# A change to a kernel

A Trainium2 kernel in raw Bass for eight cores. Each change is traced through the code before it is run; then its result is given, and at the end why.

## The inputs

From the reference program:

~~~python
kernel_name = 'mk_macaron_d1_jaxref_4096_92d49c'
def setup_inputs(seed: int = 0):
    np.random.seed(seed)
    _w = jnp.asarray
    def _L0_attn_setup():
        import jax, jax.numpy as jnp
        import numpy as np
        BH = 32
        BW = 32
        key = jax.random.key(seed)
        k1, k2, k3, k4 = jax.random.split(key, 4)
        B, S, K, N = (2, 2048, 4096, 4096)
        data = jax.random.normal(k1, (B, S, K), dtype=jnp.float32)
        weight = jax.random.normal(k2, (N, K), dtype=jnp.float32) * 0.02
        bias = jax.random.normal(k3, (N,), dtype=jnp.float32) * 0.02
        Nb, Kb = (N // BH, K // BW)
        block_on = jax.random.uniform(k4, (Nb, Kb)) < 0.3
        mask = jnp.repeat(jnp.repeat(block_on, BH, axis=0), BW, axis=1).astype(jnp.int32)
        return {'data': data, 'mask': mask, 'weight': weight, 'bias': bias}
    _L0_attn_in = _L0_attn_setup()
    def _L0_ffn_setup():
        import jax, jax.numpy as jnp
        import numpy as np
        HIDDEN = 4096
        INTER = 11008
        B, S = (4, 2048)
        def _qlinear(x, w_int8, scale):
            w = w_int8.astype(jnp.float32) * scale[:, None]
            return jnp.einsum('bsh,oh->bso', x, w)
        key = jax.random.key(seed)
        kx, kg, ku, kd, ksg, ksu, ksd = jax.random.split(key, 7)
        x = jax.random.normal(kx, (B, S, HIDDEN), dtype=jnp.float32)
        w_gate = jax.random.randint(kg, (INTER, HIDDEN), -128, 128, dtype=jnp.int32).astype(jnp.int8)
        w_up = jax.random.randint(ku, (INTER, HIDDEN), -128, 128, dtype=jnp.int32).astype(jnp.int8)
        w_down = jax.random.randint(kd, (HIDDEN, INTER), -128, 128, dtype=jnp.int32).astype(jnp.int8)
        s_gate = jax.random.uniform(ksg, (INTER,), dtype=jnp.float32, minval=0.5, maxval=1.5) * 0.01
        s_up = jax.random.uniform(ksu, (INTER,), dtype=jnp.float32, minval=0.5, maxval=1.5) * 0.01
        s_down = jax.random.uniform(ksd, (HIDDEN,), dtype=jnp.float32, minval=0.5, maxval=1.5) * 0.01
        return {'x': x, 'w_gate': w_gate, 's_gate': s_gate, 'w_up': w_up, 's_up': s_up, 'w_down': w_down, 's_down': s_down}
    _L0_ffn_in = _L0_ffn_setup()
    _d = {
        "L0_attn_data": _L0_attn_in["data"],
        "L0_attn_mask": _L0_attn_in["mask"],
        "L0_attn_weight": _L0_attn_in["weight"],
        "L0_attn_bias": _L0_attn_in["bias"],
        "L0_ffn_w_gate": _L0_ffn_in["w_gate"],
        "L0_ffn_s_gate": _L0_ffn_in["s_gate"],
        "L0_ffn_w_up": _L0_ffn_in["w_up"],
        "L0_ffn_s_up": _L0_ffn_in["s_up"],
        "L0_ffn_w_down": _L0_ffn_in["w_down"],
        "L0_ffn_s_down": _L0_ffn_in["s_down"],
    }
    _x0 = _d["L0_attn_data"]
    _d["L0_attn_data"] = jax.random.normal(jax.random.fold_in(jax.random.key(seed), 1), (2, 4096, 4096), dtype=_x0.dtype)
    del _x0
    return _d
~~~

## The kernel

This version passes the check below. Parts that the changes do not touch are left out, as marked.

~~~python
import contextlib
import numpy as np
import concourse.bass as bass
import concourse.mybir as mybir
from concourse.bass_utils import run_bass_kernel_spmd
F32 = mybir.dt.float32
F16 = mybir.dt.float16
BF16 = mybir.dt.bfloat16
I8 = mybir.dt.int8
I32 = mybir.dt.int32
U8 = mybir.dt.uint8
ALU = mybir.AluOpType
# ... lines 13 to 15 left out
D = 4096
TOK = 1024
TH = 512
NP = 43
NQ = 16
CHUNKS = [(0, 15), (15, 29), (29, 43)]
# ... lines 22 to 27 stand in the diff
ORD_STD = (JP4, JP1, JP6, JP5, JP7, JP2, JP3)
ORD_LATE = (JP1, JP2, JP6, JP5, JP7, JP3, JP4)
XREG = 16384
PLACE = (0, 2, 3, 4, 5, 6, 1)
WOFF = 7 * XREG
WPAR = 7 * 4096
TOFF = WOFF + 2 * WPAR
# ... lines 35 to 39 left out
        self.k, self.kind, self.idx, self.grp = k, kind, idx, grp
# ... lines 41 to 45 left out
        self.f, self.kind, self.idx, self.chunk, self.n = f, kind, idx, chunk, n
        self.mode = mode
        self.order = ORD_LATE if mode == "late" else ORD_STD
        self.units = []
        self.first = self.last = False
        self.stats = kind == "d" and f == 0 and chunk == len(CHUNKS) - 1
        self.gp = f * NP + idx if kind == "gu" else None
        self.gs = f * (NP - 1) + idx - 1 if kind == "gu" else None
        self.dn = None
        self.banks = ((4, 5, 6), (7, 0, 1)) if mode == "late" else ((0, 1, 2), (3, 4, 5))
def make_groups():
    groups = []
# ... lines 58 to 62 left out
        for c, (p0, p1) in enumerate(CHUNKS):
# ... lines 64 to 77 left out
def build_nc():
    nc = bass.Bass("TRN2", target_bir_lowering=False)
    x_in = nc.dram_tensor("x", [TOK, D], F32, kind="ExternalInput").ap()
    xt_in = nc.dram_tensor("xt", [32, 2, 128, TH], F32, kind="ExternalInput").ap()
    wg = nc.dram_tensor("wg", [NP, 4, 128, 2048], I8, kind="ExternalInput").ap()
    wu = nc.dram_tensor("wu", [NP, 4, 128, 2048], I8, kind="ExternalInput").ap()
    wd = [nc.dram_tensor(f"wd{c}", [NQ, 4, 128, (p1 - p0) * 128], I8,
                         kind="ExternalInput").ap()
          for c, (p0, p1) in enumerate(CHUNKS)]
    wa = nc.dram_tensor("wa", [32, 128, 4096], F32, kind="ExternalInput").ap()
    mask = nc.dram_tensor("mask", [D, D], I32, kind="ExternalInput").ap()
    sgv_d = nc.dram_tensor("sgv", [128, 86], F32, kind="ExternalInput").ap()
    suv_d = nc.dram_tensor("suv", [128, 86], F32, kind="ExternalInput").ap()
    sdv_d = nc.dram_tensor("sdv", [128, 32], F32, kind="ExternalInput").ap()
    bia_d = nc.dram_tensor("bia", [128, 32], F32, kind="ExternalInput").ap()
    idf_d = nc.dram_tensor("idf", [128, 128], F32, kind="ExternalInput").ap()
    idh_d = nc.dram_tensor("idh", [128, 128], F16, kind="ExternalInput").ap()
    onef_d = nc.dram_tensor("onef", [128, 128], F32, kind="ExternalInput").ap()
    ind4_d = nc.dram_tensor("ind4", [128, 4], F32, kind="ExternalInput").ap()
# ... lines 97 to 102 stand in the diff
    base = nc.lookup_mloc(arena_h).addr
    def sb(name, shape, dtype, off):
        return nc.alloc_sbuf_tensor_at(name, shape, dtype, offset=base + off)
    def wslot(par, s):
        return WOFF + par * WPAR + s * 4096
# ... lines 108 to 118 left out
    RT = [sb(f"RT{i}", [128, TH], F32, TOFF + 20480 + 2048 * i) for i in range(NRT)]
# ... lines 120 to 126 left out
    AT = [sb(f"AT{i}", [128, TH], F32, TOFF + 8192 + 2048 * i) for i in range(8)]
    SQA = [sb(f"SQA{i}", [128, TH], F32, wslot(0, 5) + 2048 * i) for i in range(2)]
    RL = {2: [sb(f"RLA{i}", [128, 2 * TH], F32, wslot(0, s))
              for i, s in enumerate((6, 0, 1, 2))],
          3: [sb(f"RLB{i}", [128, 2 * TH], F32, wslot(p, s))
              for i, (p, s) in enumerate(((0, 1), (0, 2), (1, 1), (1, 2)))]}
    SGP = [S5C[1], S4C[1], U2[1], U3[1]]
# ... lines 134 to 142 stand in the diff
        co[0] += nbytes
        return t
    SGV = const("SGV", [128, 86], F32, 352)
    SUV = const("SUV", [128, 86], F32, 352)
    SDV = const("SDV", [128, 32], F32, 128)
    BIA = const("BIA", [128, 32], F32, 128)
    IDF = const("IDF", [128, 128], F32, 512)
    IDH = const("IDH", [128, 128], F16, 256)
    ONEF = const("ONEF", [128, 128], F32, 512)
    IND4 = const("IND4", [128, 4], F32, 32)
    PART = [const(f"PART{i}", [128, 128], F32, 512) for i in range(2)]
    BMT = const("BMT", [128, 128], BF16, 256)
    ST6 = const("ST6", [128, 48], F32, 192)
    MV = const("MV", [128, 16], F32, 64)
    SD1 = const("SD1", [128, 8], F32, 32)
    RS1 = const("RS1", [128, 8], F32, 32)
# ... lines 159 to 164 left out
    def region(r):
        return XALL[:, PLACE[r] * 8192:(PLACE[r] + 1) * 8192]
# ... lines 167 to 171 left out
    groups = make_groups()
    NG = len(groups)
    PERF = NG // 2
    units = [u for g in groups for u in g.units]
    KF = len(units) // 2
# ... lines 177 to 191 left out
    RTILES = [(0, 1, 0), (0, 1, 1), (1, 1, 0), (1, 1, 1),
              (0, 0, 0), (1, 0, 0), (0, 0, 1), (1, 0, 1)]
    NSEQ = 8 * 48
    def r_tile(s):
        role, row, h = RTILES[s % 8]
        return row * 16 + 2 * ((s // 8) % 8) + role, h
# ... lines 198 to 219 stand in the diff
        if g.f or g.kind == "d" or g.idx < 2:
            return []
        lo = PERG * (g.idx - 2)
        return list(range(lo, min(lo + PERG, 256)))
    st = contextlib.ExitStack()
    with st:
        PS = [st.enter_context(nc.psum_tensor(f"PS{i}", [128, 512], F32))
              for i in range(8)]
        def sem(name):
# ... lines 229 to 240 stand in the diff
        r_st = [sem(f"r_st{i}") for i in range(NRT)]
# ... lines 242 to 247 stand in the diff
        pe_tr = sem("pe_tr")
        pe_msk = sem("pe_msk")
        pe_stat = sem("pe_stat")
        pe_at = [sem(f"pe_at{h}") for h in range(2)]
# ... lines 252 to 272 left out
        dv_s = [sem(f"dv_s{i}") for i in range(4)]
# ... lines 274 to 281 left out
        dv_r = sem("dv_r")
# ... lines 283 to 285 left out
        dv_bmt = sem("dv_bmt")
        dv_var = sem("dv_var")
# ... lines 288 to 297 stand in the diff
            return 16 * (u.k // 2 + 1)
        def pool_prog(g):
            def plain_load(f, r):
                if f == 1:
                    g.wait_ge(pe_at[1], 30 - 2 * r)
                src = (wg, wu)[r][0]
                for q in range(4):
                    g.dma_start(WPL[r][q][:], src[q]).then_inc(wp_ld[r], 16)
            def w_load(u, quad):
# ... lines 307 to 309 left out
                else:
                    src = (wg if u.kind == "g" else wu)[u.idx]
                old = u.k - 2
                if old >= 0:
                    g.wait_ge(pe_j[(JP1, JP2, JP7, JP4)[quad]], old + 1)
                    if quad == 0:
                        g.wait_ge(dv_s[2], old + 1)
                    if quad == 1:
                        g.wait_ge(dv_s[3], old + 1)
                    if quad == 3:
# ... lines 320 to 353 stand in the diff
            def mask_load(m):
# ... lines 355 to 360 stand in the diff
                                          cq * 512:(cq + 1) * 512]).then_inc(m_ld, 16)
            def spill(grp):
                sy.wait_ge(dv_ht, grp.gp + 1)
                dst = bass.AP(hsp.tensor, hsp.offset + grp.idx * TH,
                              [[NP * TH, 128], [128 * NP * TH, 7], [1, TH]])
# ... lines 366 to 378 stand in the diff
                    if 128 <= s - NRT < 192:
                        sy.wait_ge(ac_sq, s - NRT - 127)
                        sy.wait_ge(dv_as, s - NRT - 127)
                dk, h = r_tile(s)
                src = xt_in if s < 64 else rbuf
                sy.dma_start(RT[s % NRT][:], src[dk][h]).then_inc(r_ld[s % NRT], 16)
            def r_store(s):
                sy.wait_ge(dv_r, s + 1)
                dk, h = r_tile(s)
                dst = out_d if s >= NSEQ - 64 else rbuf
                sy.dma_start(dst[dk][h], RT[s % NRT][:]).then_inc(r_st[s % NRT], 16)
            def ln_load(ln, i):
                s = LNB[ln] * 32 + i
                h, dk = i // 16, 2 * (i % 16)
                if i >= 4:
                    sy.wait_ge(dv_ap, s - 3)
                elif ln == 2:
# ... lines 396 to 402 stand in the diff
                        sy.wait_ge(r_st[q % NRT], 16 * (q // NRT + 1))
                    else:
                        sy.wait_ge(at_st[2 * (d % 4) + h], 16 * (d // 4 + 1))
                r = rbuf[dk][h]
                b = RL[ln][i % 4][:]
                sy.dma_start(
                    bass.AP(b.tensor, b.offset, [b.ap[0], [TH, 2], [1, TH]]),
                    bass.AP(r.tensor, r.offset, [[TH, 128], [2 * 128 * TH, 2], [1, TH]])
                ).then_inc(l_ld[i % 4], 16)
            def at_load(nt, h):
                if nt >= 4:
                    e = EVI[nt - 4, h]
                    sy.wait_ge(at_st[2 * (nt % 4) + h], 16 * (nt // 4))
                    sy.wait_ge(dv_as, 64 + e + 1)
                    sy.wait_ge(ac_sq, 64 + e + 1)
                sy.dma_start(AT[2 * (nt % 4) + h][:], rbuf[nt][h]).then_inc(
                    at_ld[2 * (nt % 4) + h], 16)
            def at_store(nt, h):
                sy.wait_ge(dv_at, EVI[nt, h] + 1)
                sy.dma_start(rbuf[nt][h], AT[2 * (nt % 4) + h][:]).then_inc(
                    at_st[2 * (nt % 4) + h], 16)
            def ffn(f):
# ... lines 425 to 438 stand in the diff
                    if grp.first and grp.chunk == 0:
# ... lines 440 to 474 stand in the diff
            for i in range(NRT):
                sy.wait_ge(r_st[i], 16 * len(range(i, 192, NRT)))
            sy.wait_ge(dv_as, 64)
            sy.wait_ge(ac_sq, 64)
            for nt in range(4):
                for h in range(2):
# ... lines 481 to 503 stand in the diff
            ffn(1)
            for i in range(NRT):
                sy.wait_ge(r_st[i], 16 * len(range(i, NSEQ, NRT)))
        block.sync(sync_prog)
        def pe_prog(t):
# ... lines 509 to 514 left out
            t.matmul(PS[6][:, 0:2], ONEF[0:1, :], SRW[:], start=True, stop=True).then_inc(
                pe_scl, 1)
# ... lines 517 to 522 stand in the diff
                    for j in range(8):
                        dk = gq * 8 + j
                        ins = t.transpose(pb[:, j * 128:(j + 1) * 128],
                                          XNH[i % 2][:, dk * 128:(dk + 1) * 128], IDH[:])
# ... lines 527 to 633 left out
                    due = [m // 8 for m in pieces(grp) if m % 8 == 7]
# ... lines 635 to 641 stand in the diff
                        ins.then_inc(pe_at[h], 1)
# ... lines 643 to 649 left out
                transposes(4 + i)
# ... lines 651 to 676 stand in the diff
                t.wait_ge(wp_ld[r], 128)
            t.wait_ge(dv_at, 64)
# ... lines 679 to 683 left out
                        stat(3, 1)
# ... lines 685 to 690 stand in the diff
                             AF.Sqrt).then_inc(ac_sd, 1)
# ... lines 692 to 698 stand in the diff
                h, tb = XORDER[i]
                for gq in range(4):
                    s.wait_ge(pe_tr, 4 * i + gq + 1)
# ... lines 702 to 704 left out
                    dst = bass.AP(b.tensor, b.offset + PLACE[breg(dk, h)] * 8192
# ... lines 706 to 718 left out
            def square(s_, src, dst):
                if s_ % 64 >= 2:
                    s.wait_ge(dv_aq, s_ - 1)
                s.activation(dst, src, AF.Square).then_inc(ac_sq, 1)
            def ln_std(ln, h):
                n = 2 * LNB[ln] + h
                s.wait_ge(pe_stat, 2 * n + 1)
                s.activation(RSTD[h][:], PS[STATB[ln][h][0]][:], AF.Square).then_inc(
                    ac_msq, 1)
                s.activation(MEAN[h][:], PS[STATB[ln][h][0]][:], AF.Copy).then_inc(
                    ac_mean, 1)
                s.wait_ge(dv_var, 2 * n + 2)
                s.activation(RSTD[h][:], RSTD[h][:], AF.Sqrt).then_inc(ac_std, 1)
# ... lines 732 to 735 left out
            def late(grp):
# ... lines 737 to 751 left out
                s.wait_ge(dv_c12, ua.k + 1)
# ... lines 753 to 760 stand in the diff
                    else:
                        s.wait_ge(dv_r, 8 * prev.dn + 3)
# ... lines 763 to 773 stand in the diff
                    else:
                        s.wait_ge(dv_r, 8 * prev.dn + 4)
# ... lines 776 to 805 stand in the diff
            norm(2)
# ... lines 807 to 818 left out
# ... lines 819 to 825 stand in the diff
            ln_std(3, 1)
            ffn(1)
        block.scalar(act_prog)
        def dve_prog(v):
# ... lines 830 to 848 left out
            v.tensor_scalar(SUV[:], SUV[:], SAL[:, 1:2], 2.0 ** -25, ALU.mult,
                            ALU.mult).then_inc(dv_scl, 1)
            v.tensor_scalar(SDV[:], SDV[:], SAL[:, 0:1], 2.0 ** 24, ALU.mult,
                            ALU.mult).then_inc(dv_scl, 1)
            for i in range(8):
# ... lines 854 to 863 stand in the diff
                v.wait_ge(dv_st6, 2 * i + 1)
                v.bn_aggr(MV[:, 2 * i:2 * i + 2], ST6[:]).then_inc(dv_st6, 1)
                v.wait_ge(dv_st6, 2 * i + 2)
                v.tensor_scalar_add(MV[:, e], MV[:, e], EPS).then_inc(dv_eps, 1)
                v.wait_ge(ac_sd, i + 1)
                v.reciprocal(RS1[:, c], SD1[:, c]).then_inc(dv_scl, 1)
# ... lines 870 to 875 stand in the diff
                n = u.n * 128
                w = WSL[u.par]
                if u.k >= 2:
                    v.wait_ge(pe_j[JP5], u.k - 1)
# ... lines 880 to 937 left out
            def c12(u):
                v.wait_ge(pe_j[JP3], u.k + 1)
                v.wait_ge(dv_u2, u.k + 1)
                v.tensor_tensor(U2[u.role][:], bank(u, 2)[:], U2[u.role][:],
                                ALU.add).then_inc(dv_c12, 1)
# ... lines 943 to 1006 left out
            def add_sum(ln, n, h, first, src, ready, cnt):
                acc = {2: AC2, 3: AC3}[ln][0][h]
                v.wait_ge(ready, cnt)
                if first:
                    v.tensor_scalar_mul(acc[:], src[:], 1.0).then_inc(dv_as, 1)
                else:
                    v.wait_ge(dv_as, n)
                    v.tensor_tensor(acc[:], src[:], acc[:], ALU.add).then_inc(dv_as, 1)
            def add_sq(ln, n, h, first, src):
                acc = {2: AC2, 3: AC3}[ln][1][h]
                v.wait_ge(ac_sq, n + 1)
                if first:
                    v.tensor_scalar_mul(acc[:], src[:], 1.0).then_inc(dv_aq, 1)
                else:
                    v.wait_ge(dv_aq, n)
                    v.tensor_tensor(acc[:], src[:], acc[:], ALU.add).then_inc(dv_aq, 1)
# ... lines 1023 to 1031 stand in the diff
                            mask_piece(todo.pop(0))
# ... lines 1033 to 1041 stand in the diff
                    c22(ua)
# ... lines 1043 to 1053 left out
                    c12(ua)
                    c12(ub)
                    hidden(ub, 7)
# ... lines 1057 to 1065 stand in the diff
                    c21(u)
                    r_add(u, t)
                    if grp.stats and t:
                        down_sq(grp, t - 1)
                    c22(u)
# ... lines 1071 to 1078 stand in the diff
                r_add(ub, 5)
                if grp.stats:
                    down_sq(grp, 4)
                    down_sq(grp, 5)
                if nxt is not None:
                    for u in nxt.units:
# ... lines 1085 to 1097 stand in the diff
                u2(ub)
# ... lines 1099 to 1126 left out
            def ln_apply(ln, i):
# ... lines 1128 to 1139 left out
                v.tensor_tensor(both, both, wide(MEAN[h]), ALU.subtract).then_inc(dv_sub, 1)
                v.wait_ge(dv_sub, s + 1)
# ... lines 1142 to 1151 stand in the diff
                    bass.AP(b.tensor, b.offset + nt * 4,
                            [b.ap[0], [128, 32], [1, 4], [0, 32]]),
                    ALU.mult).then_inc(dv_wtm, 1)
            def attended(e):
                nt, h = EV[e]
                at = AT[2 * (nt % 4) + h]
                v.wait_ge(pe_at[h], nt + 1)
# ... lines 1159 to 1165 stand in the diff
            def x_all(r):
                return region(r)[:, 0:8192]
# ... lines 1168 to 1173 left out
            def t4(f):
# ... lines 1175 to 1177 left out
                v.tensor_tensor(x_all(6), x_all(3), x_all(1),
                                ALU.subtract).then_inc(dv_t4, 1)
            def ffn(f):
                gs = groups[f * PERF:(f + 1) * PERF]
                late(gs[1], gs[2])
# ... lines 1183 to 1189 stand in the diff
                                               ALU.is_gt).then_inc(dv_bmt, 1)
            late_units = groups[1].units
# ... lines 1192 to 1208 left out
            hidden_sums(0)
# ... lines 1210 to 1257 stand in the diff
                if i == 20:
# ... lines 1259 to 1288 left out
    wa = np.ascontiguousarray(np.asarray(L0_attn_weight, dtype=np.float32)
                              .reshape(32, 128, 32, 128).transpose(0, 3, 2, 1)
                              ).reshape(32, 128, D)
# ... lines 1292 to 1322 left out
~~~

## The check

Each version is built for the chip and then run in the instruction-level simulator with its race detector on. The run must end, and the outputs must be finite and agree with the reference within bounds. A version can fail by a data race, a semaphore race, a deadlock, NaN or inf, wrong values, a read of memory that it has not written, or a refusal by the build. The simulator fills memory that was never written with NaN and refuses most reads of bytes that still belong to an earlier tile.

## Change 1, to the kernel above

~~~diff
--- before.py
+++ after.py
@@ -22,6 +22,10 @@
 EPS = 1e-5
 NAT = 32
 NRT = 5
+NPRE = 7
+NAW = 9
+NF = 6
+NL = 6
 JP1, JP6, JP5, JP2, JP7, JP3, JP4 = range(7)
 BANK_OF = {JP4: 0, JP1: 0, JP2: 0, JP6: 1, JP7: 1, JP5: 2, JP3: 2}
 OPENS = (JP4, JP1, JP6, JP5)
@@ -97,6 +101,8 @@
     rbuf = nc.dram_tensor("rbuf", [32, 2, 128, TH], F32).ap()
     hsp = nc.dram_tensor("hsp", [7, 128, NP * TH], F16).ap()
     bmd = nc.dram_tensor("bmd", [128, 128], BF16).ap()
+    bmx = nc.dram_tensor("bmx", [128, D], BF16).ap()
+    awm = nc.dram_tensor("awm", [NPRE, 128, D], BF16).ap()
     out_d = nc.dram_tensor("out", [32, 2, 128, TH], F32, kind="ExternalOutput").ap()
     arena = nc.sbuf_tensor("ARENA", [128, 209216], U8)
     arena_h = arena.__enter__()
@@ -134,9 +140,15 @@
     XIN = [sb("XIN0", [128, D], F32, TOFF), sb("XIN1", [128, D], F32, TOFF + 16384),
            sb("XIN2", [128, D], F32, PLACE[1] * XREG)]
     XNH = [sb(f"XNH{p}", [128, D], F16, wslot(p, 1)) for p in range(2)]
-    AW = [sb(f"AW{i}", [128, D], BF16, PLACE[(1, 2, 4)[i // 2]] * XREG + 8192 * (i % 2))
-          for i in range(6)]
+    AWOFF = [PLACE[2] * XREG + 8192, PLACE[4] * XREG, PLACE[4] * XREG + 8192,
+             PLACE[1] * XREG, PLACE[1] * XREG + 8192, PLACE[2] * XREG,
+             wslot(0, 3), wslot(1, 2), wslot(1, 4)]
+    AW = [sb(f"AW{i}", [128, D], BF16, AWOFF[i]) for i in range(NAW)]
     BMEP = sb("BMEP", [128, D], BF16, wslot(1, 0))
+    BMQ = [sb(f"BMQ{i}", [128, 1024], BF16, PLACE[r] * XREG + 14336)
+           for i, r in enumerate((0, 3, 5, 6))]
+    AP = [sb(f"AP{i}", [128, 1024], BF16, PLACE[r] * XREG + 14336)
+          for i, r in enumerate((1, 2, 4))]
     co = [COFF]
     def const(name, shape, dtype, nbytes):
         t = sb(name, shape, dtype, co[0])
@@ -198,22 +210,25 @@
     r_seq = {}
     for s_ in range(128, 192):
         r_seq[r_tile(s_)] = s_
-    EV = ([(nt, h) for h in range(2) for nt in range(4)]
-          + [(nt, h) for nt in range(4, 28) for h in range(2)]
-          + [(nt, h) for h in range(2) for nt in range(28, 32)])
+    EV = ([(nt, h) for h in range(2) for nt in range(NF)]
+          + [(nt, h) for nt in range(NF, NAT - NL) for h in range(2)]
+          + [(nt, h) for h in range(2) for nt in range(NAT - NL, NAT)])
     EVI = {e: i for i, e in enumerate(EV)}
+    EL0, EL1 = 64 - 2 * NL, 64 - NL
     def abank(nt, h):
-        if nt < 4 or nt >= 28:
-            return 4 * h + nt % 4
+        if nt < NF:
+            return (nt + 6 * h) % 8
+        if nt >= NAT - NL:
+            return 4 * h + (nt - NAT + NL) % 4
         return 2 * (nt % 2) + h
     aprev = {}
     held = {}
     for i, e in enumerate(EV):
         aprev[e] = held.get(abank(*e))
         held[abank(*e)] = i
-    STATB = {2: ((0, 3), (4, 5)), 3: ((0, 1), (2, 3))}
+    STATB = {2: ((0, 3), (6, 7)), 3: ((0, 1), (2, 3))}
     LNB = {2: 0, 3: 1}
-    ADONE = {2: (62, 64), 3: (124, 128)}
+    ADONE = {2: (62, 64), 3: (64 + EL1, 128)}
     PLB = ((4, 5, 6, 7), (0, 1, 2, 3))
     PERG = 7
     def pieces(g):
@@ -229,12 +244,15 @@
             return st.enter_context(nc.semaphore(name))
         c_init = sem("c_init")
         x_ld = [sem(f"x_ld{i}") for i in range(3)]
+        x_half = sem("x_half")
         wp_ld = [sem(f"wp_ld{r}") for r in range(2)]
         w_ld = [[sem(f"w_ld{par}_{q}") for q in range(4)] for par in range(2)]
         h_ld = [sem(f"h_ld{r}") for r in range(7)]
         m_ld = sem("m_ld")
         b_ld = sem("b_ld")
-        a_ld = [sem(f"a_ld{i}") for i in range(6)]
+        a_ld = [sem(f"a_ld{i}") for i in range(NAW)]
+        bq_ld = sem("bq_ld")
+        ap_ld = [sem(f"ap_ld{i}") for i in range(3)]
         r_ld = [sem(f"r_ld{i}") for i in range(NRT)]
         l_ld = [sem(f"l_ld{i}") for i in range(4)]
         at_ld = [sem(f"at_ld{i}") for i in range(8)]
@@ -242,6 +260,8 @@
         at_st = [sem(f"at_st{i}") for i in range(8)]
         h_st = sem("h_st")
         b_st = sem("b_st")
+        bx_st = sem("bx_st")
+        ap_st = [sem(f"ap_st{i}") for i in range(3)]
         pe_j = [sem(f"pe_j{j}") for j in range(7)]
         pe_pl = sem("pe_pl")
         pe_scl = sem("pe_scl")
@@ -288,10 +308,18 @@
         dv_rstd = sem("dv_rstd")
         dv_sub = sem("dv_sub")
         dv_ap = sem("dv_ap")
+        dv_nrm = sem("dv_nrm")
+        dv_am = sem("dv_am")
         dv_wtm = sem("dv_wtm")
         dv_at = sem("dv_at")
         block = st.enter_context(nc.Block())
         XORDER = [(i // 4, i % 4) for i in range(8)]
+        def pre_pieces(grp):
+            if grp.f or grp.kind == "gu" or grp.chunk != 1 or grp.idx == 0:
+                return []
+            lo = 4 * (grp.idx - 1)
+            return list(range(lo, lo + 4))
+        K0 = groups[NP + NQ // 2 - 1].units[1].k
         def w_slot(u, quad):
             return WSL[u.par][(JP1, JP2, JP7, JP4)[quad]]
         def w_cnt(u):
@@ -320,34 +348,54 @@
                         g.wait_ge(dv_s[0], old + 1)
                 if u.k == KF and quad in (0, 3):
                     g.wait_ge(dv_ap, 32)
+                if u.k == KF and quad in (1, 2):
+                    g.wait_ge(pe_at[1], 25)
                 if u.k == KF + 1 and quad == 0:
-                    g.wait_ge(dv_wtm, NAT)
+                    g.wait_ge(dv_wtm, NAT - NPRE)
+                if u.k == KF + 1 and quad in (1, 2):
+                    g.wait_ge(pe_at[1], 27)
                 g.dma_start(w_slot(u, quad)[:, 0:n], src[quad]).then_inc(
                     w_ld[u.par][quad], 16)
             def a_load(nt):
-                if nt < 6:
-                    g.wait_ge(pe_j[(JP6, JP5, JP7)[nt // 2]], KF)
+                if nt < NAW:
+                    g.wait_ge(pe_j[(JP2, JP3)[nt - NPRE]], KF)
                 else:
-                    g.wait_ge(pe_at[1], nt - 5)
-                g.dma_start(AW[nt % 6][:], wa[nt]).then_inc(a_ld[nt % 6], 16)
+                    g.wait_ge(pe_at[1], nt - NAW + 1)
+                g.dma_start(AW[nt % NAW][:], wa[nt]).then_inc(a_ld[nt % NAW], 16)
+            def piece_load(p):
+                if p < 3:
+                    g.wait_ge(pe_j[(JP6, JP5, JP7)[p]], K0 + 1)
+                else:
+                    g.wait_ge(ap_st[p % 3], 16 * (p // 3))
+                g.dma_start(AP[p % 3][:], wa[p // 4][:, (p % 4) * 1024:(p % 4 + 1) * 1024]
+                            ).then_inc(ap_ld[p % 3], 16)
             for f in range(2):
                 if f == 1:
-                    for nt in range(NAT):
+                    for nt in range(NPRE, NAT):
                         a_load(nt)
+                else:
+                    g.wait_ge(x_ld[2], 16)
                 plain_load(f, 1)
                 plain_load(f, 0)
+                if f == 0:
+                    g.wait_ge(x_ld[1], 48)
                 for grp in groups[f * PERF:(f + 1) * PERF]:
+                    todo = pre_pieces(grp)
                     for quad in ((0, 1, 2, 3) if grp.mode == "late" else (3, 0, 2, 1)):
                         for u in grp.units:
                             w_load(u, quad)
+                        if todo:
+                            piece_load(todo.pop(0))
         block.gpsimd(pool_prog)
         def sync_prog(sy):
-            for dst, src in ((SGV, sgv_d), (SUV, suv_d), (SDV, sdv_d), (BIA, bia_d),
-                             (IDF, idf_d), (IDH, idh_d), (ONEF, onef_d), (IND4, ind4_d)):
-                sy.dma_start(dst[:], src).then_inc(c_init, 16)
+            sy.dma_start(XIN[0][:, 0:2048], x_in[0:128, 0:2048]).then_inc(x_half, 16)
+            sy.dma_start(XIN[0][:, 2048:4096], x_in[0:128, 2048:4096]).then_inc(x_ld[0], 16)
             for i, (h, tb) in enumerate(XORDER):
+                if i == 0:
+                    continue
                 if i >= 3:
                     sy.wait_ge(ac_nrm, i - 2)
+                    sy.wait_ge(dv_nrm, i - 2)
                 row = h * TH + tb * 128
                 sy.dma_start(XIN[i % 3][:], x_in[row:row + 128, :]).then_inc(
                     x_ld[i % 3], 16)
@@ -355,6 +403,7 @@
                 rt, cq = m // 8, m % 8
                 if m == 0:
                     sy.wait_ge(ac_nrm, 8)
+                    sy.wait_ge(dv_nrm, 8)
                 else:
                     sy.wait_ge(dv_mr, m)
                 sy.dma_start(MSK[:], mask[rt * 128:(rt + 1) * 128,
@@ -366,13 +415,6 @@
                 b = HT[:]
                 src = bass.AP(b.tensor, b.offset, [b.ap[0], [TH, 7], [1, TH]])
                 sy.dma_start(dst, src).then_inc(h_st, 16)
-            def h_load(f, c, j, k_last):
-                p0, p1 = CHUNKS[c]
-                sy.wait_ge(pe_j[j], k_last + 1)
-                if j == ORD_STD[0]:
-                    sy.wait_ge(h_st, 16 * (f * NP + p1))
-                sy.dma_start(region(j)[:, 0:(p1 - p0) * TH],
-                             hsp[j][:, p0 * TH:p1 * TH]).then_inc(h_ld[j], 16)
             def r_load(s):
                 if s % 192 >= NRT:
                     sy.wait_ge(r_st[s % NRT], 16 * (s // NRT))
@@ -396,7 +438,9 @@
                     sy.wait_ge(pe_j[(JP4, JP1, JP6, JP5)[i]], KF - 1)
                     sy.wait_ge(dv_s[(0, 2, 3, 1)[i]], KF - 1)
                 elif i == 2:
-                    sy.wait_ge(dv_wtm, NAT)
+                    sy.wait_ge(dv_wtm, NAT - NPRE)
+                elif i == 3:
+                    sy.wait_ge(pe_at[1], 26)
                 for d in (dk, dk + 1):
                     if ln == 2:
                         q = r_seq[d, h]
@@ -425,14 +469,9 @@
                 gs = groups[f * PERF:(f + 1) * PERF]
                 for gi, grp in enumerate(gs):
                     nxt = gs[gi + 1] if gi + 1 < len(gs) else None
-                    change = nxt is not None and nxt.first
-                    kl = grp.units[1].k if grp.units else None
                     if grp.kind == "gu":
                         for m in pieces(grp):
                             mask_load(m)
-                        if change:
-                            for j in ORD_STD:
-                                h_load(f, 0, j, kl)
                         spill(grp)
                         continue
                     s0 = 8 * grp.dn
@@ -440,35 +479,68 @@
                         sy.wait_ge(h_st, 16 * NP * (f + 1))
                         for s in range(s0, s0 + 3):
                             r_load(s)
-                    if f == 0 and grp.chunk == 1 and grp.first:
-                        sy.wait_ge(dv_bmt, 1)
-                        sy.dma_start(bmd, BMT[:]).then_inc(b_st, 16)
+                    if f == 0 and grp.chunk == 0:
+                        if grp.idx == 1:
+                            sy.wait_ge(dv_bmt, 1)
+                            sy.dma_start(bmd, BMT[:]).then_inc(b_st, 16)
+                        if 2 <= grp.idx < 6:
+                            block_rows(grp.idx - 2)
+                    if f == 0 and grp.chunk == 1 and grp.idx == 0:
+                        mask_quarters()
+                    todo = pre_pieces(grp)
                     end = s0 + 8 if nxt is None else NSEQ
-                    c = grp.chunk + 1
-                    if change:
-                        for j in ORD_STD[:5]:
-                            h_load(f, c, j, kl)
                     if nxt is None and f == 0:
-                        for i in range(3):
-                            ln_load(2, i)
-                        sy.wait_ge(pe_j[JP6], KF)
-                        sy.wait_ge(dv_s[3], KF)
-                        sy.wait_ge(b_st, 16)
-                        for sub in range(4):
-                            src = bass.AP(bmd.tensor, bmd.offset + sub * 128,
-                                          [[0, 32], [512, 32], [1, 128]])
-                            sy.dma_start(BMEP[sub * 32:(sub + 1) * 32, :],
-                                         src).then_inc(b_ld, 16)
-                        ln_load(2, 3)
+                        before_attention()
                     for t in range(8):
                         s = s0 + t
-                        if change and t == 4:
-                            h_load(f, c, ORD_STD[5], kl)
-                        if change and t == 6:
-                            h_load(f, c, ORD_STD[6], kl)
+                        if todo and t in (0, 4):
+                            piece_store(todo.pop(0))
+                            if t == 0:
+                                piece_store(todo.pop(0))
+                        if nxt is None and f == 0 and t == 4:
+                            aw_load(6)
+                            sy.wait_ge(dv_s[3], KF)
+                            sy.dma_start(BMEP[:], bmx).then_inc(b_ld, 16)
                         r_store(s)
                         if s + 3 < end:
                             r_load(s + 3)
+                    if todo:
+                        piece_store(todo.pop(0))
+            def block_rows(sub):
+                if sub == 0:
+                    sy.wait_ge(b_st, 16)
+                src = bass.AP(bmd.tensor, bmd.offset + sub * 128,
+                              [[0, 32], [512, 32], [1, 128]])
+                d = bmx[sub * 32:(sub + 1) * 32]
+                sy.dma_start(bass.AP(d.tensor, d.offset, [[D, 32], [128, 32], [1, 128]]),
+                             src).then_inc(bx_st, 16)
+            def mask_quarters():
+                sy.wait_ge(bx_st, 64)
+                for q, j in enumerate((JP1, JP2, JP3, JP4)):
+                    sy.wait_ge(pe_j[j], K0 + 1)
+                    sy.dma_start(BMQ[q][:], bmx[:, q * 1024:(q + 1) * 1024]).then_inc(
+                        bq_ld, 16)
+            def piece_store(p):
+                sy.wait_ge(dv_am, p + 1)
+                sy.dma_start(awm[p // 4][:, (p % 4) * 1024:(p % 4 + 1) * 1024],
+                             AP[p % 3][:]).then_inc(ap_st[p % 3], 16)
+            def aw_load(nt):
+                sy.dma_start(AW[nt][:], awm[nt]).then_inc(a_ld[nt], 16)
+            def before_attention():
+                for i in range(3):
+                    ln_load(2, i)
+                for i in range(3):
+                    sy.wait_ge(ap_st[i], 16 * len(range(i, 4 * NPRE, 3)))
+                sy.wait_ge(pe_j[JP6], KF)
+                aw_load(3)
+                aw_load(4)
+                ln_load(2, 3)
+                sy.wait_ge(pe_j[JP5], KF)
+                aw_load(5)
+                aw_load(0)
+                sy.wait_ge(pe_j[JP7], KF)
+                aw_load(1)
+                aw_load(2)
             ffn(0)
             for i in range(4, 12):
                 ln_load(2, i)
@@ -481,23 +553,21 @@
                     at_load(nt, h)
             for i in range(12, 32):
                 ln_load(2, i)
-            for e, (nt, h) in enumerate(EV[:56]):
+            for e, (nt, h) in enumerate(EV[:EL1]):
+                if e == EL0:
+                    for i in range(4):
+                        ln_load(3, i)
                 at_store(nt, h)
-                if e >= 2:
-                    pt, ph = EV[e - 2]
-                    at_load(pt + 4, ph)
-            at_load(EV[54][0] + 4, EV[54][1])
-            at_load(EV[55][0] + 4, EV[55][1])
-            for i in range(4):
-                ln_load(3, i)
-            for e in range(56, 60):
+                if e >= 2 and EV[e - 2][0] + 4 < NAT:
+                    at_load(EV[e - 2][0] + 4, EV[e - 2][1])
+            i = 4
+            for e in range(EL1, 64):
                 at_store(*EV[e])
-            i = 4
-            for e in range(60, 64):
-                for _ in range(3):
+                if e >= EL1 + 1 and EV[e - 1][0] + 4 < NAT:
+                    at_load(EV[e - 1][0] + 4, EV[e - 1][1])
+                for _ in range(2):
                     ln_load(3, i)
                     i += 1
-                at_store(*EV[e])
             while i < 32:
                 ln_load(3, i)
                 i += 1
@@ -517,6 +587,8 @@
             def transposes(i):
                 t.wait_ge(ac_nrm, i + 1)
                 for gq in range(4):
+                    if gq == 2:
+                        t.wait_ge(dv_nrm, i + 1)
                     if i > 0:
                         t.wait_ge(ac_xt, 4 * (i - 1) + gq + 1)
                     pb = PS[gq][:].bitcast(F16)
@@ -635,7 +707,7 @@
             def attend(nt, h, lo, hi):
                 for kk in range(lo, hi):
                     ins = t.matmul(PS[abank(nt, h)][:],
-                                   AW[nt % 6][:, kk * 128:(kk + 1) * 128],
+                                   AW[nt % NAW][:, kk * 128:(kk + 1) * 128],
                                    xtile(kk, h), start=kk == 0, stop=kk == 31,
                                    skip_group_check=True)
                     if kk == 31:
@@ -651,26 +723,32 @@
             t.wait_ge(ac_xt, 32)
             plain(1, 0, 32)
             strassen(0)
-            t.wait_ge(dv_wtm, 4)
+            for nt in range(NF):
+                t.wait_ge(a_ld[nt], 16)
             for h in range(2):
                 for i in range(16):
                     t.wait_ge(dv_ap, 16 * h + i + 1)
                     for kk in (2 * i, 2 * i + 1):
-                        for nt in range(4):
+                        for nt in range(NF):
+                            if kk == 0 and (nt, h) in aprev and aprev[nt, h] is not None:
+                                t.wait_ge(dv_at, aprev[nt, h] + 1)
                             attend(nt, h, kk, kk + 1)
                     if h == 0 and i == 3:
                         stat(2, 1)
-            for nt in range(4, 28):
-                t.wait_ge(dv_wtm, nt + 1)
+            for nt in range(NF, NAT - NL):
+                if nt < NPRE:
+                    t.wait_ge(a_ld[nt], 16)
+                else:
+                    t.wait_ge(dv_wtm, nt - NPRE + 1)
                 for h in range(2):
                     t.wait_ge(dv_at, aprev[nt, h] + 1)
                     attend(nt, h, 0, 32)
             for h in range(2):
-                for nt in range(28, 32):
-                    t.wait_ge(dv_wtm, nt + 1)
+                for nt in range(NAT - NL, NAT):
+                    t.wait_ge(dv_wtm, nt - NPRE + 1)
                     t.wait_ge(dv_at, aprev[nt, h] + 1)
                     attend(nt, h, 0, 16)
-                    if h == 1 and nt == 28:
+                    if h == 1 and nt == NAT - NL:
                         stat(3, 0)
                     attend(nt, h, 16, 32)
             for r in range(2):
@@ -685,6 +763,17 @@
             strassen(1)
         block.tensor(pe_prog)
         def act_prog(s):
+            for dst, src in ((IDH, idh_d), (SGV, sgv_d), (SUV, suv_d), (IDF, idf_d),
+                             (ONEF, onef_d), (SDV, sdv_d), (BIA, bia_d), (IND4, ind4_d)):
+                s.dma_start(dst[:], src).then_inc(c_init, 16)
+            def h_load(grp, j):
+                c = 0 if grp.kind == "gu" else grp.chunk + 1
+                p0, p1 = CHUNKS[c]
+                s.wait_ge(pe_j[j], grp.units[1].k + 1)
+                if j == ORD_STD[0]:
+                    s.wait_ge(h_st, 16 * (grp.f * NP + p1))
+                s.dma_start(region(j)[:, 0:(p1 - p0) * TH],
+                            hsp[j][:, p0 * TH:p1 * TH]).then_inc(h_ld[j], 16)
             def norm(i):
                 s.wait_ge(dv_eps, i + 1)
                 s.activation(SD1[:, i:i + 1], MV[:, 2 * i + 1:2 * i + 2],
@@ -692,7 +781,7 @@
                 s.wait_ge(dv_nb, i + 1)
                 if i >= 2:
                     s.wait_ge(pe_tr, 4 * (i - 1))
-                s.activation(XNH[i % 2][:], XIN[i % 3][:], AF.Identity,
+                s.activation(XNH[i % 2][:, 0:2048], XIN[i % 3][:, 0:2048], AF.Identity,
                              bias=NB1[:, i:i + 1], scale=RS1[:, i:i + 1]).then_inc(
                                  ac_nrm, 1)
             def to_regions(i):
@@ -753,8 +842,9 @@
                 silu(ua, 1, U2[0], U2[0])
                 s.wait_ge(dv_c21, ua.k + 1)
                 silu(ua, 2, S4C[0], S4C[0])
-            def std(grp, prev):
+            def std(grp, prev, nxt):
                 ua, ub = grp.units
+                change = nxt is not None and nxt.first
                 for u in grp.units:
                     if prev.kind == "gu":
                         s.wait_ge(dv_h, 4 * prev.gp + HCNT[prev.mode][3])
@@ -763,11 +853,18 @@
                     s.wait_ge(pe_j[JP4], u.k + 1)
                     s.activation(S4C[u.role][:], PS[grp.banks[u.role][0]][:],
                                  AF.Copy).then_inc(ac_s4, 1)
+                if change:
+                    h_load(grp, JP4)
                 for u in grp.units:
                     s.wait_ge(dv_u3, u.k - 1)
                     s.wait_ge(pe_j[JP1], u.k + 1)
                     s.activation(S1C[u.role][:], PS[grp.banks[u.role][0]][:],
                                  AF.Copy).then_inc(ac_s1, 1)
+                if change:
+                    h_load(grp, JP1)
+                if prev.stats:
+                    for i in (6, 7):
+                        down_square(prev, i)
                 for u in grp.units:
                     if prev.kind == "gu":
                         s.wait_ge(dv_h, 4 * prev.gp + HCNT[prev.mode][5])
@@ -776,30 +873,45 @@
                     s.wait_ge(pe_j[JP5], u.k + 1)
                     s.activation(S5C[u.role][:], PS[grp.banks[u.role][2]][:],
                                  AF.Copy).then_inc(ac_s5, 1)
+                if change:
+                    h_load(grp, JP6)
+                    h_load(grp, JP5)
                 if grp.kind == "gu":
                     s.wait_ge(dv_c21, ua.k + 1)
                     silu(ua, 2, S4C[0], S4C[0])
                     s.wait_ge(dv_c22, ua.k + 1)
                     silu(ua, 3, S5C[0], S5C[0])
+                if change:
+                    h_load(grp, JP7)
+                if grp.kind == "gu":
                     s.wait_ge(dv_h, 4 * prev.gp + HCNT[prev.mode][0])
                     s.wait_ge(pe_j[JP2], ua.k + 1)
                     silu(ua, 0, SG0, PS[grp.banks[0][0]])
+                if change:
+                    h_load(grp, JP2)
+                if grp.kind == "gu":
                     s.wait_ge(dv_c12, ua.k + 1)
                     silu(ua, 1, U2[0], U2[0])
+                if change:
+                    h_load(grp, JP3)
                 if grp.stats:
-                    for i in range(8):
-                        q = 8 * grp.dn + i
-                        if grp.last and i == 7:
-                            ln_std(2, 0)
-                        s.wait_ge(dv_r, q + 1)
-                        square(q - 128, RT[q % NRT][:], PS[6 + q % 2][:])
+                    for i in range(6):
+                        down_square(grp, i)
+                    if grp.last:
+                        down_square(grp, 6)
+                        ln_std(2, 0)
+                        down_square(grp, 7)
+            def down_square(grp, i):
+                q = 8 * grp.dn + i
+                s.wait_ge(dv_r, q + 1)
+                square(q - 128, RT[q % NRT][:], PS[6 + q % 2][:])
             def ffn(f):
                 gs = groups[f * PERF:(f + 1) * PERF]
                 for x in range(4):
                     plain_silu(f, x)
                 late(gs[1])
-                for grp, prev in zip(gs[2:], gs[1:]):
-                    std(grp, prev)
+                for i in range(2, len(gs)):
+                    std(gs[i], gs[i - 1], gs[i + 1] if i + 1 < len(gs) else None)
             norm(0)
             norm(1)
             to_regions(0)
@@ -819,7 +931,7 @@
             ffn(0)
             ln_std(2, 1)
             for e, (nt, h) in enumerate(EV):
-                if e == 60:
+                if e == EL1:
                     ln_std(3, 0)
                 s.wait_ge(dv_at, e + 1)
                 square(64 + e, AT[2 * (nt % 4) + h][:], SQA[e % 2][:])
@@ -854,10 +966,14 @@
                 m = slice(2 * i, 2 * i + 1)
                 e = slice(2 * i + 1, 2 * i + 2)
                 c = slice(i, i + 1)
-                v.wait_ge(x_ld[i % 3], 16 * (i // 3 + 1))
-                if i > 0:
+                if i == 0:
+                    v.wait_ge(x_half, 16)
+                else:
+                    v.wait_ge(x_ld[i % 3], 16 * (i // 3 + 1))
                     v.wait_ge(dv_eps, i)
                 for q in range(8):
+                    if i == 0 and q == 4:
+                        v.wait_ge(x_ld[0], 16)
                     ins = v.bn_stats(ST6[:, q * 6:(q + 1) * 6],
                                      XIN[i % 3][:, q * 512:(q + 1) * 512])
                 ins.then_inc(dv_st6, 1)
@@ -870,6 +986,11 @@
                 v.wait_ge(dv_scl, 9 + i + 1)
                 v.tensor_scalar(NB1[:, c], MV[:, m], RS1[:, c], -1.0, ALU.mult,
                                 ALU.mult).then_inc(dv_nb, 1)
+                if i >= 2:
+                    v.wait_ge(pe_tr, 4 * (i - 1))
+                v.tensor_scalar(XNH[i % 2][:, 2048:4096], XIN[i % 3][:, 2048:4096],
+                                MV[:, m], RS1[:, c], ALU.subtract, ALU.mult).then_inc(
+                                    dv_nrm, 1)
             main(v)
         def main(v):
             def sums_a(u):
@@ -1023,9 +1144,10 @@
             def down_sq(grp, t):
                 n = 8 * grp.dn + t - 128
                 add_sq(2, n, RTILES[t][2], n < 2, PS[6 + t % 2])
-            def std(grp, nxt):
+            def std(grp, prev, nxt):
                 ua, ub = grp.units
                 todo = pieces(grp)
+                ahead = pre_pieces(grp)
                 def mask_due(n):
                     for _ in range(n):
                         if todo:
@@ -1033,9 +1155,16 @@
                 sums_b(ua)
                 sums_b(ub)
                 mask_due(1)
+                if prev.stats:
+                    down_sq(prev, 6)
+                    down_sq(prev, 7)
+                if ahead:
+                    mask_ahead(ahead.pop(0))
                 u2(ua)
                 u2(ub)
                 mask_due(1)
+                if ahead:
+                    mask_ahead(ahead.pop(0))
                 if grp.kind == "gu":
                     u3(ua)
                     c21(ua)
@@ -1057,9 +1186,6 @@
                     hidden_sums(grp.gp)
                     mask_due(1)
                     return
-                final = grp.stats and grp.last
-                if final:
-                    wtm(0)
                 for u in grp.units:
                     t = 2 * u.role
                     u3(u)
@@ -1071,8 +1197,8 @@
                     r_add(u, t + 1)
                     if grp.stats:
                         down_sq(grp, t)
-                if final:
-                    wtm(1)
+                if ahead:
+                    mask_ahead(ahead.pop(0))
                 r_add(ua, 4)
                 if grp.stats:
                     down_sq(grp, 3)
@@ -1085,13 +1211,24 @@
                         sums_a(u)
                 c12(ua)
                 r_add(ua, 6)
-                if final:
+                if grp.stats and grp.last:
                     return
                 c12(ub)
                 r_add(ub, 7)
-                if grp.stats:
-                    down_sq(grp, 6)
-                    down_sq(grp, 7)
+                if ahead:
+                    mask_ahead(ahead.pop(0))
+            def mask_ahead(p):
+                nt, q = p // 4, p % 4
+                v.wait_ge(ap_ld[p % 3], 16 * (p // 3 + 1))
+                if p < 4:
+                    v.wait_ge(bq_ld, 64)
+                w, b = AP[p % 3][:], BMQ[q][:]
+                blocks = bass.AP(w.tensor, w.offset, [w.ap[0], [128, 8], [32, 4], [1, 32]])
+                v.tensor_tensor(
+                    blocks, blocks,
+                    bass.AP(b.tensor, b.offset + nt * 4,
+                            [b.ap[0], [128, 8], [1, 4], [0, 32]]),
+                    ALU.mult).then_inc(dv_am, 1)
             def late(grp, nxt):
                 ua, ub = grp.units
                 u2(ua)
@@ -1142,10 +1279,10 @@
                 v.tensor_tensor(bass.AP(r.tensor, r.offset, [r.ap[0], [TH, 2], [1, TH]]),
                                 both, wide(RSTD[h]), ALU.mult).then_inc(dv_ap, 1)
             def wtm(nt):
-                v.wait_ge(a_ld[nt % 6], 16 * (nt // 6 + 1))
-                if nt == 0:
-                    v.wait_ge(b_ld, 64)
-                w, b = AW[nt % 6][:], BMEP[:]
+                v.wait_ge(a_ld[nt % NAW], 16 * (nt // NAW + 1))
+                if nt == NPRE:
+                    v.wait_ge(b_ld, 16)
+                w, b = AW[nt % NAW][:], BMEP[:]
                 blocks = bass.AP(w.tensor, w.offset, [w.ap[0], [128, 32], [32, 4], [1, 32]])
                 v.tensor_tensor(
                     blocks, blocks,
@@ -1159,7 +1296,9 @@
                 v.wait_ge(at_ld[2 * (nt % 4) + h], 16 * (nt // 4 + 1))
                 v.scalar_tensor_tensor(at[:], PS[abank(nt, h)][:], BIA[:, nt:nt + 1],
                                        at[:], ALU.add, ALU.add).then_inc(dv_at, 1)
-                add_sum(3, 64 + e, h, nt == 0, at, dv_at, e + 1)
+            def att_sum(e):
+                nt, h = EV[e]
+                add_sum(3, 64 + e, h, nt == 0, AT[2 * (nt % 4) + h], dv_at, e + 1)
             def att_sq(e):
                 nt, h = EV[e]
                 add_sq(3, 64 + e, h, nt == 0, SQA[e % 2])
@@ -1183,7 +1322,7 @@
                 for i in range(2, len(gs)):
                     grp = gs[i]
                     nxt = gs[i + 1] if i + 1 < len(gs) else None
-                    std(grp, nxt)
+                    std(grp, gs[i - 1], nxt)
                     if f == 0 and grp.first and grp.chunk == 0:
                         v.wait_ge(pe_msk, 32)
                         v.tensor_single_scalar(BMT[:], PS[6][:, 0:128], 0.0,
@@ -1210,48 +1349,44 @@
             ffn(0)
             g_last = groups[PERF - 1]
             ln_var(2, 0)
+            c12(g_last.units[1])
             ln_rstd(2, 0)
-            wtm(2)
-            wtm(3)
             for i in range(32):
                 ln_apply(2, i)
                 if i == 1:
-                    c12(g_last.units[1])
                     r_add(g_last.units[1], 7)
                     down_sq(g_last, 6)
                     down_sq(g_last, 7)
                 if i == 7:
                     ln_var(2, 1)
                     ln_rstd(2, 1)
-            wtm(4)
-            attended(0)
-            attended(1)
-            att_sq(0)
-            wtm(5)
-            attended(2)
-            att_sq(1)
-            attended(3)
-            att_sq(2)
-            wtm(6)
-            for e in range(4, 8):
+                if i == 17:
+                    for e in range(4):
+                        attended(e)
+            for e in range(4):
+                att_sum(e)
+                att_sq(e)
+            wtm(7)
+            for e in range(4, 64 - NL):
                 attended(e)
-                att_sq(e - 1)
-            for e in range(8, 60):
-                attended(e)
-                att_sq(e - 1)
+                att_sum(e)
+                if e == 8:
+                    wtm(8)
                 nt, h = EV[e]
-                if (h == 1 or nt >= 28) and nt + 3 < NAT:
+                if e >= 2 * NF and (h == 1 or nt >= NAT - NL) and nt + 3 < NAT:
                     wtm(nt + 3)
-            att_sq(59)
+                att_sq(e)
             late_units = groups[PERF + 1].units
             ln_var(3, 0)
             ln_rstd(3, 0)
+            e = EL1
             for i in range(32):
                 ln_apply(3, i)
-                if i in (2, 5, 8, 11):
-                    e = 60 + i // 3
+                if i % 2 == 0 and e < 64:
                     attended(e)
+                    att_sum(e)
                     att_sq(e)
+                    e += 1
                 if i == 14:
                     ln_var(3, 1)
                     ln_rstd(3, 1)
~~~

### Trace

1. Hunks in order.
- Constants NPRE=7, NAW=9, NF=6, NL=6; DRAM tensors `bmx` and `awm`.
- AW becomes nine slots through AWOFF; BMQ and AP sit at byte 14336 of regions.
- EV, `abank`, STATB and ADONE are re-cut.
- New semaphores x_half, bq_ld, ap_ld, bx_st, ap_st, dv_nrm, dv_am.
- Pool gains `piece_load`, fewer `a_load` calls and new waits.
- Sync splits the first x load, drops the constant loads and `h_load`, and gains `block_rows`, `mask_quarters`, `piece_store`, `aw_load`, `before_attention` and a new EV loop.
- PE attention uses six leading rows. ACT takes the constants and `h_load`, halves `norm`, and moves squares 6 and 7.
- DVE writes half of XNH, masks pieces ahead, and re-orders the attention and the last `c12`.

2. XNH halves. For i≥2 DVE waits `pe_tr, 4 * (i - 1)`, so transposes i-2 have ended. RS1 is covered by `dv_scl, 9 + i + 1`. PE waits `dv_nrm, i + 1` at gq 2, and XIN reuse waits both ac_nrm and dv_nrm at i-2. At i=0 the second half waits `x_ld[0], 16`. On Pool, `x_ld[1], 48` counts i=1,4,7; the plain weights are issued before it, so no cycle appears.

3. BMQ and AP bytes. Chunk 1 has 14 blocks: 14·512·2 = 14336 bytes, and 14336+2048 = 16384. Chunk 0 uses 15360, so its readers must finish: K0 is chunk 0's last unit and the waits are at K0+1. AP regions 1,2,4 are JP6, JP5, JP7; BMQ regions 0,3,5,6 are JP1, JP2, JP3, JP4. Both match their waits.

4. Pieces: seven groups of four give 28. Could Pool and DVE block each other? Piece 3 needs store 0, hence `mask_ahead(0)` after `sums_b` of group 1, whose four quads are issued before piece 3. Piece 6 needs store 3, which follows `sums_a` of the next group; quads 3, 0 and 2 precede piece 6. The body of `sums_a` is left out, so this stays unsettled, though quad 1 appears to belong to `sums_b`.

5. `h_load` on ACT: each waits pe_j[j] for the second unit. After JP6 and JP5 come JP7, JP2, JP3; JP1 and JP5 are already copied out of banks 0 and 2, and JP6 in bank 1 is drained by DVE. ACT's wait therefore has nothing behind it that PE needs to reach the waited product.

6. Squares 6 and 7 of a stats group run in the next group's `std`. ACT reaches them after S1C, DVE after `sums_b`; the order of dv_aq stays 6, 7, then the next 0. For the last group, square 6 needs dv_aq 61 and `down_sq(5)` gives 62.

7. Attention banks: nt<6 takes 0–5 for h=0, and 6,7,0,1,2,3 for h=1. Stat (2,1) uses 6 and 7; `dv_ap` 17 follows `ln_rstd(2,1)`, so the first use has its order. Bank 5 is read by the last `c12`, now ahead of `ln_apply(2, 0)`. (5,1) takes bank 3 after e=3, and the four attended at i=17 give dv_at 4.

8. EV tail. At e=52 sync runs `ln_load(3, 2)`, needing dv_wtm 25, i.e. `wtm(31)`, done after `attended(54)`. AT for e=52,53,54 was loaded at sync trips 46, 48, 50, so DVE gets there. At e=59 `at_load(30,1)` needs the sum and square of 58; both are already reachable. This tail terminates.

9. AW slots, each against the previous owner. Slots of a parity are indexed by JP number: RLA at slots 6,0,1,2 waits on JP4, JP1, JP6, JP5, and JP2 is 3. `before_attention` waits JP6, JP5, JP7 at KF before AW 3,4 / 5,0 / 1,2 in regions 1, 2, 4, after every ap_st count. AW7 at `wslot(1, 2)` is JP5's slot, loaded after JP2 reaches KF; AW8 is JP7's, after JP3. Those are covered by PE order.

10. AW6 is `wslot(0, 3)`, JP2's weight slot at parity 0. Pool confirms it: quad 1 goes to `WSL[u.par][...JP2...]`, and the reload at `u.k == KF` waits `pe_at[1], 25`, AW6's last use (nt=24). There are 42·2+24·2 = 132 units, so the last parity-0 unit is 130, `ua` of the last group. Freeing the slot needs pe_j[JP2] ≥ 131.

11. Does sync have that? At t==4 it runs `aw_load(6)`, whose body is only a `dma_start`. Its latest PE wait is `sy.wait_ge(pe_j[JP7], KF)`. ORD_STD runs JP7 before JP2. `wait_ge(dv_s[3], KF)` comes after `aw_load(6)`, and covers DVE's sums, not PE.

12. Could PE run unit by unit, so that JP7 of 131 implies JP2 of 130? ACT copies JP4 of both units before JP1 of either, and DVE does `u3(ua)`, `u3(ub)`, then `r_add(ua, 4)`, `r_add(ub, 5)`, `c12(ua)`. ACT's `h_load(grp, JP7)`, which waits for the second unit, sits before the JP2 silu of the first. All of this points to product by product: JP7 of 130 and 131, then JP2 of 130. The PE loop itself is left out.

13. Could dv_r close it? Before t==4 sync has passed `r_store(s0 + 3)`, so dv_r = s0+4. Tiles 0–3 are row 1, built by u3, c21 and c22; row 0 starts at tile 4. Its store comes after `aw_load(6)`. `r_load(s0 + 6)` at t=3 waits only on tile s0+1's square and sum. Pool's wait on JP2 for AW7 is another queue's and gives sync no order.

14. So a DMA writes 8192 bytes from `wslot(0, 3)` while nothing orders it after PE's reads for JP2 of unit 130. PE may well be past them in time, but only by timing. The Trainium skill's overview says the engines run in parallel and synchronize only through semaphores.

15. BMEP right after is sound: JP1's slot at parity 1 is implied by JP7 at KF, and dv_s[3] is waited.

16. Weighing: deadlock suspicions closed except for unseen `sums_a`; bank and semaphore counts agree. The AW6 load without a JP2 wait is the one fault on the printed lines, and a race detector working by order would report it. The forecast is a data race on wslot(0,3), with the residual doubt in the unprinted PE loop.

Verdict before the run: it fails with a data race (chance of passing: 35 in 100).

### Result

The version failed with a data race.

~~~text
RaceCondition: Single-core race (core 0)
WRITE(AW6_125) without proper synchronization with prior op READ(W0S3_47) which is PE instruction #14716, but this WRITE is only synchronized with PE instructions through #14715. The current op is SDMA packets on HWDGE queue of SP (qSPDynamicHW) engines 0,1,2,3,4,5,6,7,8,9,10,11,12,13,14,15 (#734 on engine 0).
Prior Instruction I-22943 :  PE Matmult out=[dt.float32@PS0_set:[[512, 128], [1, 512]]] in=[dt.float16@XALL_43_set+32768:[[57344, 128], [1, 512]], dt.float16@W0S3_47_set:[[2048, 128], [1, 128]]] start_tensor_calc=False stop_tensor_calc=False tile_size=(128, 128) tile_position=(0, 0) 
Current Instruction I-4776 :  SP DMACopy out=[dt.bfloat16@AW6_125_set:[[4096, 128], [1, 4096]]] in=[dt.bfloat16@awm_set+3145728:[[4096, 128], [1, 4096]]] queue=qSPDynamicHW mode=Copy oob_is_err=True cce_op=AluOpType.bypass single_packet=False ant_dge_precooked=True  update:S[a_ld6]+=16
~~~

## Trying a fix

Steps 10 to 14 found this fault: AW6 is `wslot(0, 3)`, W0S3 in the message. PE #14716 reads it at XALL offset 32768, region JP2, into PS0. SP is ordered only through #14715. The repair needs `pe_j[JP2]` at `KF - 1`, unit 130's count, before `aw_load(6)`.

~~~diff
--- before.py
+++ after.py
@@ -499,4 +499,5 @@
                                 piece_store(todo.pop(0))
                         if nxt is None and f == 0 and t == 4:
+                            sy.wait_ge(pe_j[JP2], KF - 1)
                             aw_load(6)
                             sy.wait_ge(dv_s[3], KF)
~~~

AW6's 8192 bytes span parity 0's JP2 and JP7 slots; the new wait covers JP2, `before_attention` covers JP7, and `ln_load(2, 2)` covers `dv_s[3]`. Tiles through s0+6 are requested and four stores issued before it, so JP2 of unit 130 likely needs nothing sync still holds. Left: a cycle in unprinted PE lines, or a later race in the new attention order, though its printed bank and slot counts agree. Chance of passing: 80 in 100.

The patched version stopped with an error in the simulator.

~~~text
RuntimeError: Attempt to update semaphore #124 a_ld0 in software dma but it must start at 0 and instead its value is 16
~~~

### A second try, on top of the first

The simulator now refuses an update, not an ordering: the race on AW6 is not reported, but this error could have stopped the run before or after it. The message names `a_ld0`: the first software DMA on a semaphore must find it at 0, and here it found 16. In `aw_load(0)` sync adds 16 to `a_ld[0]` on its hardware queue. Later Pool's `a_load(9)` uses `a_ld[nt % NAW]`, again `a_ld[0]`, as its first software DMA there. Slots 1 to 6 repeat this with nt 10 to 15; slots 7 and 8 are Pool's alone. A repair needs the seven sync loads on a semaphore of their own. One suffices if PE waits for its total, 16·7 = 112, since no partial total names a tile. `wtm` must then count Pool's loads alone: `(nt - NPRE) // NAW + 1`.

~~~diff
--- before.py
+++ after.py
@@ -252,4 +252,5 @@
         b_ld = sem("b_ld")
         a_ld = [sem(f"a_ld{i}") for i in range(NAW)]
+        aw_ld = sem("aw_ld")
         bq_ld = sem("bq_ld")
         ap_ld = [sem(f"ap_ld{i}") for i in range(3)]
@@ -527,5 +528,5 @@
                              AP[p % 3][:]).then_inc(ap_st[p % 3], 16)
             def aw_load(nt):
-                sy.dma_start(AW[nt][:], awm[nt]).then_inc(a_ld[nt], 16)
+                sy.dma_start(AW[nt][:], awm[nt]).then_inc(aw_ld, 16)
             def before_attention():
                 for i in range(3):
@@ -725,6 +726,5 @@
             plain(1, 0, 32)
             strassen(0)
-            for nt in range(NF):
-                t.wait_ge(a_ld[nt], 16)
+            t.wait_ge(aw_ld, 16 * NPRE)
             for h in range(2):
                 for i in range(16):
@@ -738,7 +738,5 @@
                         stat(2, 1)
             for nt in range(NF, NAT - NL):
-                if nt < NPRE:
-                    t.wait_ge(a_ld[nt], 16)
-                else:
+                if nt >= NPRE:
                     t.wait_ge(dv_wtm, nt - NPRE + 1)
                 for h in range(2):
@@ -1281,5 +1279,5 @@
                                 both, wide(RSTD[h]), ALU.mult).then_inc(dv_ap, 1)
             def wtm(nt):
-                v.wait_ge(a_ld[nt % NAW], 16 * (nt // NAW + 1))
+                v.wait_ge(a_ld[nt % NAW], 16 * ((nt - NPRE) // NAW + 1))
                 if nt == NPRE:
                     v.wait_ge(b_ld, 16)
~~~

Pool alone now raises `a_ld`, each from 0. The counts fit: nt 7 to 15 wait 16, nt 16 to 24 wait 32, nt 25 to 31 wait 48. PE waits for 112 after `strassen(0)`, and sync issues all seven loads needing only earlier PE work, so no cycle appears. Risks are one more semaphore against the 256 on the core, of which some are reserved, and a race or deadlock in the attention tail that the early stops hid. Chance of passing: 77 in 100.

The patched version passed the check.

The passing run confirms both repairs together: the JP2 wait cures the race, and `aw_ld` ends the shared use. The patched version was not run on a chip. "needing only earlier PE work" is false: sync also waits for `dv_r`, `ap_st` and `dv_s`. `t.wait_ge(aw_ld, 16 * NPRE)` orders more than needed: the first six rows now also wait for AW6, which they do not read. A semaphore for each tile would let each row wait for its own tile.

## Why change 1 failed

A write must be ordered after prior reads of the same bytes. Before the change the attention weights lay in regions only, and each load of the first six waited for its region's product: `g.wait_ge(pe_j[(JP6, JP5, JP7)[nt // 2]], KF)`.

On a chip, weights could be overwritten under the matmul: the Trainium skill's overview calls unsynchronized access to the same memory a real hazard.

The second fault has another rule. The Trainium skill's page on DMA asks for a dedicated semaphore that is 0 at its first DMA use, and the simulator refuses the first software DMA on a semaphore that something else has already raised and that is not at 0. Before the change Pool issued every `a_load` and nothing else raised `a_ld`.

The trace in hindsight. Steps 10, 11 and 14 decided the race. Step 16 was wrong to call it "the one fault on the printed lines": `a_ld` was raised from sync's hardware queue and then from Pool, and no step asked which kind of DMA raises it, though counts were compared. Two slips did not matter. Step 13 says `r_load(s0 + 6)` "waits only on tile s0+1's square and sum"; it also waits `r_st[s % NRT]`. Steps 9, 10 and 15 treat "JP5's slot", "JP2's weight slot" and "JP1's slot" as the whole tile, but 8192 bytes span two 4096-byte slots: AW7 covers slots 2 and 3, AW8 slots 4 and 5, AW6 slots 3 and 4, BMEP slots 0 and 1. The product-by-product PE order in step 12 was inferred with the loop left out; the race message supports it. Step 4 left `sums_a` unsettled; the patched version leaves that code alone and passes, so no deadlock there.

To carry over. When a DMA is moved to a buffer that shares bytes with weight slots, list every slot its bytes cover and check that the DMA is ordered, by its own queue's waits or through another engine's, after the last read of each slot by any engine, not merely after an earlier product in the order. When it is moved to another queue, check also that it does not raise a semaphore which a software DMA of Pool must later find at 0.
